# A change to a kernel

A Trainium2 kernel in raw Bass. Each change is traced through the code before it is run; then its result is given, and at the end why.

## The inputs

The reference program's inputs, by name, type and shape:

~~~text
L0_attn_x: float32 [4, 2048, 256]
L0_attn_Wq_down: float32 [256, 1024]
L0_attn_Wk_down: float32 [256, 1024]
L0_attn_Wv_down: float32 [256, 1024]
L0_attn_Wq_up_c: float32 [64, 8]
L0_attn_Wq_up_e: float32 [64, 8]
L0_attn_Wk_up_c: float32 [64, 8]
L0_attn_Wk_up_e: float32 [64, 8]
L0_attn_Wv_up: float32 [64, 16]
L0_attn_Wc: float32 [256, 256]
L0_ffn_Wr: float32 [256, 8]
L0_ffn_br: float32 [8]
L0_ffn_W1: float32 [8, 256, 512]
L0_ffn_b1: float32 [8, 512]
L0_ffn_W2: float32 [8, 512, 256]
L0_ffn_b2: float32 [8, 256]
~~~

## The kernel

This version passes the check below. Parts that the changes do not touch are left out, as marked.

~~~python
from contextlib import ExitStack
import concourse.bass as bass
from concourse import mybir
P = 128
B, T, C = 4, 2048, 256
H, L, DH = 16, 64, 16
DHE = DH // 2
E, F = 8, 512
EPS = 1e-5
TB = 512
TILES = TB // P
CH = T // TB
NB = B * CH
QT = T // P
CC = C // P
# ... lines 16 to 21 left out
PRIMED = 1
# ... lines 23 to 30 left out
class Steps:
    def __init__(self, engine, sem, base=0):
        self.engine, self.sem, self.base, self.n = engine, sem, base, 0
    def done(self, instruction):
        instruction.then_inc(self.sem, 1)
        self.n += 1
        self.engine.wait_ge(self.sem, self.base + self.n)
def layer_norm_stats(nc, steps, x, stats, mv, var, rstd, tmp, alone):
    for j in range(TILES):
        last = nc.vector.bn_stats(stats[:, j, :], x[:, j, :])
    steps.done(last)
    steps.engine.sem_inc(alone, 1)
    for j in range(TILES):
        last = nc.vector.bn_aggr(mv[:, j, :], stats[:, j, :])
    steps.done(last)
    steps.done(nc.vector.tensor_scalar(var[:, :], mv[:, :, 1], EPS, None, ALU.add))
    steps.done(nc.vector.tensor_scalar(tmp[:, :].bitcast(I32), var[:, :].bitcast(I32), 1, None,
                                       ALU.logical_shift_right))
    steps.done(nc.vector.tensor_scalar(rstd[:, :].bitcast(I32), tmp[:, :].bitcast(I32), -1.0, RSQRT_MAGIC,
                                       ALU.mult, ALU.add))
    for _ in range(3):
        steps.done(nc.vector.tensor_tensor(tmp[:, :], rstd[:, :], rstd[:, :], ALU.mult))
        steps.done(nc.vector.scalar_tensor_tensor(out=tmp[:, :], in0=tmp[:, :], scalar=-0.5, in1=var[:, :],
                                                  op0=ALU.mult, op1=ALU.mult))
        steps.done(nc.vector.scalar_tensor_tensor(out=rstd[:, :], in0=tmp[:, :], scalar=1.5, in1=rstd[:, :],
                                                  op0=ALU.add, op1=ALU.mult))
# ... lines 57 to 62 left out
def make_identity(nc, eng, ident, sem):
    nc.gpsimd.memset(ident[:, :], 0.0).then_inc(sem, 1)
    eng.wait_ge(sem, 1)
    nc.gpsimd.affine_select(out=ident[:, :], in_=ident[:, :], compare_op=ALU.not_equal, fill=1.0, base=0,
                            pattern=[[-1, P]], channel_multiplier=1).then_inc(sem, 1)
def project(nc, x, downs, ups, rope_cos, rope_sin, parts_dram, v_dram):
    NDOWN = 3
    with ExitStack() as ctx:
        def sb(name, shape, dt):
            return ctx.enter_context(nc.sbuf_tensor(name, shape, dt))
        def sem(name):
            return ctx.enter_context(nc.semaphore(name))
        def bank(name):
            return ctx.enter_context(nc.psum_tensor(name, [P, 512], F32))
        ident = sb("ident1", [P, P], F32)
# ... lines 78 to 87 left out
        stats = sb("stats", [P, TILES, 6], F32)
        mv = sb("mv", [P, TILES, 2], F32)
        var = sb("var", [P, TILES], F32)
        rstd = sb("rstd", [P, TILES], F32)
        tmp = sb("tmp", [P, TILES], F32)
        xt_hi = sb("xt_hi", [P, 2, CC, TB], F32R)
# ... lines 94 to 100 left out
        ps_t = [bank(f"ps_t{i}") for i in range(CC)]
# ... lines 102 to 114 left out
        x_in = [sem(f"x_in{u}") for u in range(2)]
        dve_step = sem("dve_step1")
        dve_alone = sem("dve_alone1")
        pool_alone = sem("pool_alone1")
        xn_made = sem("xn_made1")
# ... lines 120 to 140 left out
        def _(sp):
# ... lines 142 to 153 left out
            def load_x(n, u):
                sp.dma_start(xin[:, u, :, :], x_v[n, :, :, :]).then_inc(x_in[u], 16)
            def store(n, u):
                sp.wait_ge(part3_made, 4 * n + 4 + PRIMED)
                for i, (t, half) in enumerate(PROJ):
                    to = parts_dram[t, :, half, :, :, bass.ds(n * TB, TB)]
                    sp.dma_start(to.rearrange("s j h n -> (j h) s n"),
                                 parts[:, u, i, :, :]).then_inc(parts_out[u], 16)
                sp.wait_ge(v_copied, 2 * n + 2 + PRIMED)
                sp.dma_start(v_dram[:, :, bass.ds(n * TILES, TILES), :, :].rearrange("a p j h d -> p a (j h d)"),
                             v_out[:, u, :, :, :, :].rearrange("p a j h d -> p a (j h d)")).then_inc(v_stored[u], 16)
            for u in range(2):
                load_x(u, u)
            with sp.Fori(0, NB // 2 - 1) as k:
                for u in range(2):
                    store(2 * k + u, u)
                    sp.wait_ge(xn_made, 2 * k + u + 1)
# ... lines 171 to 173 left out
            for u in range(2):
                sp.wait_ge(parts_out[u], NB // 2 * 4 * 16 + 16 * PRIMED)
                sp.wait_ge(v_stored[u], NB // 2 * 16 + 16 * PRIMED)
        @block.gpsimd
        def _(pool):
# ... lines 179 to 181 left out
            make_identity(nc, pool, ident, ident_made)
# ... lines 183 to 186 left out
            with pool.Fori(0, B) as b:
                with pool.Fori(0, CH // 2) as c2:
                    for u in range(2):
                        n = (b * (CH // 2) + c2) * 2 + u
                        for i in range(2):
                            pool.wait_ge(swap_made, 2 * n + i + 1)
                            pool.sem_inc(pool_alone, 1)
                            nc.gpsimd.tensor_tensor(out=swapped[:, i, :], in0=swapped[:, i, :],
                                                    in1=sin[:, bass.ds((c2 * 2 + u) * TB, TB)],
                                                    op=ALU.mult).then_inc(sine_made, 1)
                        for i in range(4):
# ... lines 198 to 200 left out
                            nc.gpsimd.tensor_tensor(out=parts[:, u, i, 2, :], in0=rest[:, i, :],
                                                    in1=parts[:, u, i, 1, :],
                                                    op=ALU.subtract).then_inc(part3_made, 1)
        @block.scalar
        def _(act):
            act.sem_inc(raw_copied, PRIMED)
            act.sem_inc(v_copied, PRIMED)
            for g in range(NDOWN * 4):
                act.wait_ge(down_turned, g + 1)
                nc.scalar.copy(down_t[:, g // 4, 2 * (g % 4):2 * (g % 4) + 2, :].rearrange("p a n -> p (a n)"),
                               ps_p[g % 4][:, :]).then_inc(down_copied, 1)
            for m in range(NDOWN):
                act.wait_ge(folded, m + 1)
                nc.scalar.copy(w_hi[:, m, :, :].rearrange("p a n -> p (a n)"), ps_p[m][:, :]).then_inc(w_hi_made, 1)
            act.wait_ge(ones_set, 1)
            with act.Fori(0, NB // 2) as k:
                for u in range(2):
                    n = 2 * k + u
                    for a in range(CC):
                        act.wait_ge(xt_turned, CC * n + a + 1 + PRIMED)
                        nc.scalar.copy(xt_hi[:, u, a, :], ps_t[a][:, :]).then_inc(xt_hi_made, 1)
                    act.wait_ge(parts_out[u], k * (4 * 16) + 16 * PRIMED)
                    act.wait_ge(v_stored[u], k * 16 + 16 * PRIMED)
                    for i in range(2):
                        act.wait_ge(projected, 4 * n + i + 1)
                        nc.scalar.copy(parts[:, u, i, 0, :], ps_p[i][:, :]).then_inc(part1_made, 1)
                    act.wait_ge(raw_read, 2 * n + PRIMED)
                    for i in range(2):
                        act.wait_ge(projected, 4 * n + i + 3)
                        nc.scalar.copy(raw[:, i, :], ps_p[2 + i][:, :]).then_inc(raw_copied, 1)
                    for j in range(2):
                        act.wait_ge(v_projected, 2 * n + j + 1)
                        for s in range(2):
                            last = nc.scalar.copy(
                                v_out[:, u, :, 2 * j + s, :, 0:DH],
                                ps_v[j][:, s * C:(s + 1) * C].rearrange("p (a h d) -> p a h d", a=HG, h=GH))
                        last.then_inc(v_copied, 1)
                    for i in range(2):
                        act.wait_ge(turned_made, 2 * n + i + 1)
                        nc.scalar.copy(parts[:, u, 2 + i, 0, :], turned[:, i, :]).then_inc(part1_made, 1)
        @block.vector
        def _(dve):
            for s in (raw_read, plain_rest, xt_lo_made):
                dve.sem_inc(s, PRIMED)
            for m in range(NDOWN):
                dve.wait_ge(w_hi_made, m + 1)
                nc.vector.tensor_tensor(out=w_lo[:, m, :, :].rearrange("p a n -> p (a n)"), in0=ps_p[m][:, :],
                                        in1=w_hi[:, m, :, :].bitcast(F32).rearrange("p a n -> p (a n)"),
                                        op=ALU.subtract).then_inc(w_made, 1)
            dve.wait_ge(rope_in, 2 * 16)
            STEPS = LN_STEPS + 2
            with dve.Fori(0, B) as b:
                with dve.Fori(0, CH // 2) as c2:
                    for u in range(2):
                        k = b * (CH // 2) + c2
                        n = 2 * k + u
                        steps = Steps(dve, dve_step, n * STEPS)
                        dve.wait_ge(x_in[u], 16 * k + 16)
                        layer_norm_stats(nc, steps, xin[:, u, :, :], stats, mv, var, rstd, tmp, dve_alone)
                        dve.wait_ge(xt_turned, CC * n + PRIMED)
                        for j in range(TILES):
                            last = nc.vector.tensor_scalar(xn[:, u, j, :], xin[:, u, j, :], mv[:, j, 0:1],
                                                           rstd[:, j:j + 1], ALU.subtract, ALU.mult)
                        last.then_inc(xn_made, 1)
                        for a in range(CC):
                            dve.wait_ge(xt_hi_made, CC * n + a + 1)
                            nc.vector.tensor_tensor(out=xt_lo[:, u, a, :], in0=ps_t[a][:, :],
                                                    in1=xt_hi[:, u, a, :].bitcast(F32),
                                                    op=ALU.subtract).then_inc(xt_lo_made, 1)
                        dve.wait_ge(part3_made, 4 * n + PRIMED)
                        for i in range(2):
                            dve.wait_ge(part1_made, 4 * n + i + 1)
                            last = nc.vector.tensor_tensor(out=rest[:, i, :], in0=ps_p[i][:, :],
                                                           in1=parts[:, u, i, 0, :], op=ALU.subtract)
# ... lines 275 to 277 left out
                        for i in range(2):
                            dve.wait_ge(raw_copied, 2 * n + i + 1 + PRIMED)
                            dve.sem_inc(dve_alone, 1)
                            nc.vector.stream_shuffle(swapped[:, i, :], raw[:, i, :],
                                                     [j ^ H for j in range(32)]).then_inc(swap_made, 1)
                            nc.vector.tensor_tensor(out=turned[:, i, :], in0=raw[:, i, :],
                                                    in1=cos[:, bass.ds((c2 * 2 + u) * TB, TB)],
                                                    op=ALU.mult).then_inc(raw_read, 1)
                        for i in range(2):
                            dve.wait_ge(raw_read, 2 * n + i + 1 + PRIMED)
                            dve.wait_ge(sine_made, 2 * n + i + 1)
                            nc.vector.tensor_tensor(out=turned[:, i, :], in0=turned[:, i, :],
                                                    in1=swapped[:, i, :], op=ALU.add).then_inc(turned_made, 1)
                        for i in range(2):
                            dve.wait_ge(part1_made, 4 * n + i + 3)
                            steps.done(nc.vector.tensor_tensor(out=rest[:, 2 + i, :], in0=turned[:, i, :],
                                                               in1=parts[:, u, 2 + i, 0, :], op=ALU.subtract))
# ... lines 295 to 298 left out
        def _(pe):
# ... lines 300 to 302 left out
            for g in range(NDOWN * 4):
                if g >= 4:
                    pe.wait_ge(down_copied, g - 3)
                for s in range(2):
                    pair = 2 * (g % 4) + s
                    for a in range(CC):
                        at = s * C + a * P
                        last = nc.tensor.transpose(ps_p[g % 4][:, at:at + P],
                                                   down[:, g // 4, a, pair * P:(pair + 1) * P], ident[:, :])
# ... lines 312 to 314 left out
            for m in range(NDOWN):
                for a in range(CC):
                    for pair in range(HP):
                        to = ps_p[m][:, a * C:(a + 1) * C]
# ... lines 319 to 322 left out
                        last = nc.tensor.matmul(to, down_t[:, m, pair, a * P:(a + 1) * P],
# ... lines 324 to 326 left out
                                                skip_group_check=True)
                last.then_inc(folded, 1)
            pe.wait_ge(w_made, NDOWN)
            with pe.Fori(0, NB // 2) as k:
                for u in range(2):
                    n = 2 * k + u
                    pe.wait_ge(xn_made, n + 1)
                    pe.wait_ge(xt_lo_made, CC * n + PRIMED)
                    for a in range(CC):
                        for j in range(TILES):
                            last = nc.tensor.transpose(ps_t[a][:, j * P:(j + 1) * P],
                                                       xn[:, u, j, a * P:(a + 1) * P], ident[:, :])
                        last.then_inc(xt_turned, 1)
                    pe.wait_ge(xt_lo_made, CC * n + CC + PRIMED)
                    for i, (m, half) in enumerate(PROJ):
                        pe.wait_ge(plain_rest if i < 2 else raw_copied, 2 * n + PRIMED)
                        for a in range(CC):
                            cols = slice(half * P, (half + 1) * P)
                            last = three_products(nc, ps_p[i][:, :],
                                                  (w_hi[:, m, a, cols], w_lo[:, m, a, cols]),
                                                  (xt_hi[:, u, a, :], xt_lo[:, u, a, :]), a == 0, a == CC - 1)
                        last.then_inc(projected, 1)
                    pe.wait_ge(v_copied, 2 * n + PRIMED)
                    for j in range(TILES):
                        for a in range(CC):
                            cols = slice(j * P, (j + 1) * P)
                            last = three_products(nc, ps_v[j // 2][:, (j % 2) * C:(j % 2 + 1) * C],
                                                  (xt_hi[:, u, a, cols], xt_lo[:, u, a, cols]),
# ... lines 355 to 365 left out
    steps = [(c, kt) for c in range(CH) for kt in range((c + 1) * TILES)]
# ... lines 367 to 432 left out
def attend(nc, parts_dram, v_dram, minus_dram, y_dram):
    STEPS, PLAN, EARLY_PIECES, LATE_AHEAD, width = attention_plan()
    NSTEP = len(STEPS)
    NITEM = 2 * NSTEP
# ... lines 437 to 439 left out
    assert NRING % RING == 0 and NSTEP % 4 == 0
# ... lines 441 to 444 left out
    with ExitStack() as ctx:
        def sb(name, shape, dt):
            return ctx.enter_context(nc.sbuf_tensor(name, shape, dt))
        def sem(name):
            return ctx.enter_context(nc.semaphore(name))
# ... lines 450 to 456 left out
        ident = sb("ident2", [P, P], F32)
# ... lines 458 to 482 left out
        pe_alone = sem("pe_alone2")
        dve_alone = sem("dve_alone2")
# ... lines 485 to 490 left out
        dve_step = sem("dve_step2")
        block = ctx.enter_context(nc.Block())
        def windows(eng, body):
            with eng.Fori(0, NG // 2 - 1) as k:
# ... lines 495 to 498 left out
        def plan_of(last):
            ring = 0
            for e in PLAN:
                if last and (e[0] == "max" and e[4] or e[0] in ("chain", "turn_max") and not e[1]):
                    continue
                yield e, ring
                ring += PLACES.get(e[0], 0)
        @block.sync
        def _(sp):
# ... lines 508 to 510 left out
            def load(g, u):
                b, hg = g // HG, g % HG
                at = 0
                for i in range(PARTS):
                    n = PARTS - i
                    q_rows, k_rows = (parts_dram[t, :, :, :, bass.ds(hg * GH, GH), bass.ds(b * T, T)]
                                      for t in range(2))
                    for _ in range(n):
                        sp.dma_start(q_st[at:at + DH, u, :, :],
                                     q_rows[i].rearrange("f j h n -> (f j) h n")).then_inc(loaded, 16)
                        at += DH
                    sp.dma_start(k_st[at - n * DH:at, u, :, :],
                                 k_rows[0:n].rearrange("s f j h n -> (s f j) h n")).then_inc(loaded, 16)
                sp.dma_start(v_sb[:, u, :, :, :].rearrange("p k h d -> p (k h d)"),
                             v_dram[hg, :, bass.ds(b * QT, QT), :, :].rearrange("p k h d -> p (k h d)")
                             ).then_inc(loaded, 16)
# ... lines 527 to 533 left out
            load(0, 0)
            sp.wait_ge(piece_taken, NEARLY + RING * PRIMED)
            place_minus(0, False, 1)
            def body(w, u, last):
                if not last:
                    sp.wait_ge(summed, NSTEP * w + 4 * PRIMED)
                    load(w + 1, 1 - u)
                for e, ring in plan_of(last):
# ... lines 542 to 544 left out
                    elif e[0] == "turn_out":
                        c = e[1]
                        sp.wait_ge(piece_taken, RING0 + NRING * w + ring + 1 + RING * PRIMED)
                        to = y_dram[bass.ds((w // HG) * T + c * TB, TB), bass.ds((w % HG) * (GH * DH), GH * DH)]
# ... lines 549 to 555 left out
        def _(pool):
            make_identity(nc, pool, ident, ident_made)
# ... lines 558 to 580 left out
        def _(act):
            act.sem_inc(exp_made, 2 * PRIMED)
            act.sem_inc(out_copied, PRIMED)
            def body(w, u, last):
                for e, _ in plan_of(last):
                    if e[0] == "scores":
# ... lines 587 to 590 left out
                        if pair == 0:
                            act.wait_ge(summed, NSTEP * w + s + PRIMED)
# ... lines 593 to 596 left out
                    elif e[0] == "sum" and STEPS[e[1]][1] == (STEPS[e[1]][0] + 1) * TILES - 1:
                        s = e[1]
                        act.wait_ge(summed, NSTEP * w + s + 1 + 4 * PRIMED)
                        nc.scalar.copy(out_sb[:, STEPS[s][0] % 2, :], ps_o[:, :]).then_inc(out_copied, 1)
            windows(act, body)
        @block.vector
        def _(dve):
# ... lines 604 to 607 left out
            nc.vector.tensor_copy(ident_bf[:, :], ident[:, :]).then_inc(ident_bf_made, 1)
            dve.wait_ge(causal_made, 2)
            dve.wait_ge(maxes_clear, 1)
            def take(e, parity):
# ... lines 612 to 617 left out
                return nc.vector.tensor_tensor_reduce(junk[:, parity, 0:w], bank[:, 0:w], causal[:, TB - w:TB], 1.0, NEG,
                                                      ALU.add, ALU.max, to)
            def split_minus(steps, late):
# ... lines 621 to 625 left out
                steps.done(nc.vector.tensor_tensor(out=rest, in0=m, in1=parts[0], op=ALU.subtract))
                steps.done(nc.vector.tensor_copy(parts[1], rest))
                nc.vector.tensor_tensor(out=parts[2], in0=rest, in1=parts[1], op=ALU.subtract).then_inc(minus_made, 1)
# ... lines 629 to 636 left out
            steps = Steps(dve, dve_step)
# ... lines 638 to 643 left out
            def body(w, u, last):
                steps = Steps(dve, dve_step, CHAIN_STEPS + 2 * CHAIN_STEPS * w)
                for e, ring in plan_of(last):
                    n = RING0 + NRING * w + ring
                    bank = ps_m[(RING0 + ring) % RING]
                    if e[0] == "max":
                        dve.wait_ge(piece_made, n + 1)
                        if e[3] == e[1] // TILES:
                            dve.sem_inc(dve_alone, 1)
# ... lines 653 to 661 left out
                    elif e[0] == "turn_out":
# ... lines 663 to 668 left out
                        nc.vector.tensor_tensor(out=y_sb[:, c % 2, :, :, :], in0=src[:, :, :, 0:DH],
                                                in1=rec[:, c % 2, :, :].unsqueeze(3).broadcast_to([P, TILES, GH, DH]),
                                                op=ALU.mult).then_inc(piece_taken, 1)
            windows(dve, body)
        @block.tensor
        def _(pe):
# ... lines 675 to 682 left out
            def turn_max(bank, late):
                n = GH * (QT - EARLY if late else EARLY)
                for part in range(PARTS):
                    last = nc.tensor.transpose(bank[:, :].bitcast(BF16)[0:n, part * P:(part + 1) * P],
                                               minus_parts[:, part, 0:n], ident_bf[:, :])
# ... lines 688 to 698 left out
            def body(w, u, last):
                ahead = False
                for e, ring in plan_of(last):
# ... lines 702 to 718 left out
                    elif e[0] == "sum":
# ... lines 720 to 728 left out
                        for h in range(GH):
                            mm = nc.tensor.matmul(ps_o[32 * h:32 * h + VW, lo:TB], v_sb[:, u, kt, h, :],
                                                  prob[:, s % 4, h, lo:TB], start=(kt == 0),
                                                  stop=(r == TILES - 1), skip_group_check=True)
                        mm.then_inc(summed, 1)
                    elif e[0] == "turn_out":
# ... lines 735 to 737 left out
                        pe.sem_inc(pe_alone, 1)
                        for j in range(TILES):
                            mm = nc.tensor.transpose(bank[:, j * P:(j + 1) * P],
                                                     out_sb[:, c % 2, j * P:(j + 1) * P], ident[:, :])
# ... lines 742 to 745 left out
                            ahead = True
                        pe.wait_ge(piece_taken, n + 1)
                        piece(e, bank, 1 - u if e[4] else u).then_inc(piece_made, 1)
                    elif e[0] == "turn_max":
                        pe.wait_ge(minus_made, 2 * w + (2 if e[1] else 3))
                        pe.wait_ge(piece_taken, n + 1)
                        pe.sem_inc(pe_alone, 1)
                        turn_max(bank, e[1]).then_inc(piece_made, PLACES["turn_max"])
            windows(pe, body)
WCH = 512
W_PER_LOOP = 2
def mix(nc, x, y_dram, wc, wr, br, w1, w2, w_sb, logits, xt_dram, x1_dram):
    w_hi, w_lo = w_sb
    with ExitStack() as ctx:
        def sb(name, shape, dt):
            return ctx.enter_context(nc.sbuf_tensor(name, shape, dt))
        def sem(name):
            return ctx.enter_context(nc.semaphore(name))
        def bank(name):
            return ctx.enter_context(nc.psum_tensor(name, [P, 512], F32))
        ident = sb("ident3", [P, P], F32)
        wc_sb = sb("wc_sb", [P, CC, C], F32)
        wr_sb = sb("wr_sb", [P, CC, E], F32)
        br_sb = sb("br_sb", [E, 1], F32)
        raw = sb("w_raw", [P, 2 * W_PER_LOOP, WCH], F32)
        y_in = sb("y_in", [P, 2, TILES, C], F32)
        x_in = sb("x_in", [P, 2, TILES, C], F32)
        yt = sb("yt", [P, 1, CC, TB], F32)
        stats = sb("stats3", [P, TILES, 6], F32)
        mv = sb("mv3", [P, TILES, 2], F32)
        var = sb("var3", [P, TILES], F32)
        rstd = sb("rstd3", [P, TILES], F32)
        tmp = sb("tmp3", [P, TILES], F32)
        xt = sb("xt", [P, 1, CC, TB], F32)
        xt_hi = sb("xt_hi3", [P, 1, CC, TB], F32R)
        xt_lo = sb("xt_lo3", [P, 1, CC, TB], F32R)
        by_expert = sb("by_expert", [E, TB], F32)
        ps_t = [bank(f"ps_yt{i}") for i in range(CC)]
        ps_x = [bank(f"ps_x{i}") for i in range(2)]
        ps_u = [bank(f"ps_u{i}") for i in range(CC)]
        ps_r = bank("ps_r")
        ps_l = bank("ps_l")
        ident_made = sem("ident_made3")
        weights_in = sem("weights_in3")
        y_loaded = [sem(f"y_loaded{u}") for u in range(2)]
        raw_in = sem("raw_in")
        w_hi_made = sem("w_hi_made3")
        w_lo_made = sem("w_lo_made3")
        y_turned = sem("y_turned")
        yt_made = sem("yt_made")
        mixed = sem("mixed")
        x1_made = sem("x1_made")
        dve_step = sem("dve_step3")
        dve_alone = sem("dve_alone3")
        sp_alone = sem("sp_alone3")
        pool_alone = sem("pool_alone3")
        pe_alone = sem("pe_alone3")
# ... lines 803 to 809 stand in the diff
        by_expert_made = sem("by_expert_made")
        logits_turned = sem("logits_turned")
        logits_made = sem("logits_made")
        x1_stored = sem("x1_stored")
        xt_stored = sem("xt_stored")
        x_v = x.rearrange("b (c j p) d -> (b c) p j d", p=P, j=TILES)
        y_v = y_dram.rearrange("(n j p) d -> n p j d", p=P, j=TILES)
        x1_v = x1_dram.rearrange("(n j p) d -> n p j d", p=P, j=TILES)
# ... lines 818 to 823 stand in the diff
            sp.sem_inc(xt_stored, 32 * PRIMED)
            sp.dma_start(wc_sb[:, :, :], wc.rearrange("(a p) n -> p a n", p=P)).then_inc(weights_in, 16)
            sp.dma_start(wr_sb[:, :, :], wr.rearrange("(a p) n -> p a n", p=P)).then_inc(weights_in, 16)
            sp.dma_start(br_sb[:, :], br.rearrange("(e a) -> e a", a=1)).then_inc(weights_in, 16)
            def load(n, u):
                sp.dma_start(y_in[:, u, :, :], y_v[n, :, :, :]).then_inc(y_loaded[u], 16)
                sp.dma_start(x_in[:, u, :, :], x_v[n, :, :, :]).then_inc(y_loaded[u], 16)
            def load_weights(k):
                sp.wait_ge(w_lo_made, 2 * W_PER_LOOP * k + PRIMED)
                sp.sem_inc(sp_alone, 1)
                for i in range(W_PER_LOOP):
# ... lines 835 to 867 stand in the diff
                    chunk = W_PER_LOOP * k + (i % W_PER_LOOP) + (i // W_PER_LOOP) * (NB // 2 * W_PER_LOOP)
                    pool.wait_ge(raw_in, 16 * 2 * W_PER_LOOP * (k + 1))
                    pool.sem_inc(pool_alone, 1)
                    nc.gpsimd.tensor_copy(w_hi[:, bass.ds(chunk, 1), :].rearrange("p a n -> p (a n)"),
                                          raw[:, i, :]).then_inc(w_hi_made, 1)
                    pool.wait_ge(w_hi_made, 2 * W_PER_LOOP * k + i + 1)
                    pool.sem_inc(pool_alone, 1)
                    nc.gpsimd.tensor_tensor(
                        out=w_lo[:, bass.ds(chunk, 1), :].rearrange("p a n -> p (a n)"), in0=raw[:, i, :],
                        in1=w_hi[:, bass.ds(chunk, 1), :].bitcast(F32).rearrange("p a n -> p (a n)"),
                        op=ALU.subtract).then_inc(w_lo_made, 1)
                for u in range(2):
                    n = 2 * k + u
                    for i in range(W_PER_LOOP):
                        split(W_PER_LOOP * u + i)
                    for a in range(CC):
                        pool.wait_ge(hi_made, CC * n + a + 1)
                        nc.gpsimd.tensor_tensor(out=xt_lo[:, 0, a, :], in0=xt[:, 0, a, :],
                                                in1=xt_hi[:, 0, a, :].bitcast(F32),
                                                op=ALU.subtract).then_inc(lo_made, 1)
# ... lines 888 to 980 stand in the diff
    HALF = NB // 2 * W_PER_LOOP
    with ExitStack() as ctx:
        def sb(name, shape, dt):
            return ctx.enter_context(nc.sbuf_tensor(name, shape, dt))
        def sem(name):
            return ctx.enter_context(nc.semaphore(name))
        b1_sb = sb("b1_sb", [P, E, FO], F32)
        b2_sb = sb("b2_sb", [P, E, C], F32)
        rank = sb("rank", [P, E], F32)
        hot = [sb(f"hot{i}", [P, NB * TILES, E], F32) for i in range(2)]
        score = sb("score", [P, NB * TILES, E], F32)
        rest = sb("rest4", [P, NB * TILES, E], F32)
        best = [sb(f"best{i}", [P, NB * TILES], F32) for i in range(2)]
        top = sb("top", [P, NB * TILES], F32)
        ratio = sb("ratio", [P, NB * TILES], F32)
        share = [sb(f"share{i}", [P, NB * TILES], F32) for i in range(2)]
        gates = sb("gates", [P, NB * TILES, E], F32)
        gate = sb("gate", [P, 2, TILES, E], F32)
        xt_hi = sb("xt_hi4", [P, 2, CC, TB], F32R)
        xt_lo = sb("xt_lo4", [P, 2, CC, TB], F32R)
        acc = sb("acc", [P, 2, TILES, C], F32)
        h = sb("h", [P, 2, TB], F32)
        h_hi = sb("h_hi", [P, 2, TB], F32R)
        h_lo = sb("h_lo", [P, 2, TB], F32R)
        ps_h = [ctx.enter_context(nc.psum_tensor(f"ps_h{i}", [P, 512], F32)) for i in range(2)]
        ps_y = [ctx.enter_context(nc.psum_tensor(f"ps_y{i}", [P, 512], F32)) for i in range(4)]
        biases_in = sem("biases_in")
        block_in = [sem(f"block_in{u}") for u in range(2)]
        rank_set = sem("rank_set")
        gate_step = sem("gate_step")
        distance_made = sem("distance_made")
        ratio_made = sem("ratio_made")
        gate_copied = sem("gate_copied")
        h_psum = sem("h_psum")
        h_made = sem("h_made")
        lo_made = sem("lo_made4")
        y_complete = sem("y_complete")
        acc_step = sem("acc_step")
        sp_alone = sem("sp_alone4")
        out_stored = [sem(f"out_stored{u}") for u in range(2)]
        out_v = out.rearrange("b (c j p) d -> (b c) p j d", p=P, j=TILES)
        x1_v = x1_dram.rearrange("(n j p) d -> n p j d", p=P, j=TILES)
        LAYERS = [(e, f) for e in range(E) for f in range(FO)]
        NL = len(LAYERS)
        GATHER = 2 * TILES
        ACCS = GATHER * E
        block = ctx.enter_context(nc.Block())
        @block.sync
        def _(sp):
            def load(n, u):
                sp.dma_start(xt_hi[:, u, :, :].bitcast(F32), xt_dram[0, n, :, :, :]).then_inc(block_in[u], 16)
                sp.dma_start(xt_lo[:, u, :, :].bitcast(F32), xt_dram[1, n, :, :, :]).then_inc(block_in[u], 16)
                sp.dma_start(acc[:, u, :, :], x1_v[n, :, :, :]).then_inc(block_in[u], 16)
            def store(n, u, k):
                sp.wait_ge(acc_step, ACCS * n + ACCS + 2 * GATHER)
                sp.sem_inc(sp_alone, 1)
                sp.dma_start(out_v[n, :, :, :], acc[:, u, :, :]).then_inc(out_stored[u], 16)
            load(0, 0)
# ... lines 1039 to 1041 left out
            sp.dma_start(b2_sb[:, :, :].rearrange("p e c -> p (e c)"),
                         b2.rearrange("(a e) c -> a (e c)", a=1).broadcast_to([P, E * C])).then_inc(biases_in, 16)
            load(1, 1)
            with sp.Fori(0, NB // 2 - 1) as k:
                for u in range(2):
                    store(2 * k + u, u, k)
                    sp.wait_ge(out_stored[u], 16 * (k + 1))
                    sp.sem_inc(sp_alone, 1)
                    load(2 * k + 2 + u, u)
            for u in range(2):
                store(NB - 2 + u, u, NB // 2 - 1)
            for u in range(2):
                sp.wait_ge(out_stored[u], 16 * NB // 2)
        @block.scalar
        def _(act):
# ... lines 1057 to 1060 left out
            with act.Fori(0, NB // 2) as k:
                for u in range(2):
                    n = 2 * k + u
                    for i, (e, f) in enumerate(LAYERS):
                        act.wait_ge(lo_made, NL * n + i - 1 + 2 * PRIMED)
                        act.wait_ge(h_psum, NL * n + i + 1)
                        nc.scalar.activation(h_hi[:, i % 2, :], ps_h[i % 2][:, :], ACT.Relu,
                                             bias=b1_sb[:, e, f:f + 1])
                        nc.scalar.activation(h[:, i % 2, :], ps_h[i % 2][:, :], ACT.Relu,
                                             bias=b1_sb[:, e, f:f + 1]).then_inc(h_made, 1)
        @block.vector
        def _(dve):
            dve.sem_inc(lo_made, 2 * PRIMED)
            dve.sem_inc(acc_step, 2 * GATHER)
            steps = Steps(dve, gate_step)
            for e in range(E):
                last = nc.vector.memset(rank[:, e:e + 1], float(E - e))
            steps.done(last)
            tokens = [P, NB * TILES, E]
            for i in range(2):
                values = logits if i == 0 else rest
# ... lines 1082 to 1085 left out
                steps.done(nc.vector.tensor_tensor(out=score[:, :, :], in0=score[:, :, :],
                                                   in1=rank[:, :].unsqueeze(1).broadcast_to(tokens), op=ALU.mult))
# ... lines 1088 to 1091 left out
                if i == 0:
                    steps.done(nc.vector.scalar_tensor_tensor(out=rest[:, :, :], in0=hot[0][:, :, :], scalar=NEG,
                                                              in1=logits[:, :, :], op0=ALU.mult, op1=ALU.add))
            nc.vector.tensor_tensor(out=ratio[:, :], in0=best[1][:, :], in1=best[0][:, :],
                                    op=ALU.subtract).then_inc(distance_made, 1)
            dve.wait_ge(ratio_made, 1)
            steps.done(nc.vector.tensor_scalar(share[1][:, :], ratio[:, :], 1.0, None, ALU.add))
            steps.done(nc.vector.reciprocal(share[0][:, :], share[1][:, :]))
            steps.done(nc.vector.tensor_tensor(out=share[1][:, :], in0=ratio[:, :], in1=share[0][:, :], op=ALU.mult))
            for i in range(2):
                steps.done(nc.vector.tensor_tensor(out=hot[i][:, :, :], in0=hot[i][:, :, :],
                                                   in1=share[i][:, :].unsqueeze(2).broadcast_to(tokens),
                                                   op=ALU.mult))
            steps.done(nc.vector.tensor_tensor(out=gates[:, :, :], in0=hot[0][:, :, :], in1=hot[1][:, :, :],
                                               op=ALU.add))
            dve.wait_ge(biases_in, 32)
            with dve.Fori(0, NB // 2) as k:
                for u in range(2):
# ... lines 1110 to 1112 left out
                    nc.vector.tensor_copy(gate[:, u, :, :],
                                          gates[:, bass.ds(n * TILES, TILES), :]).then_inc(gate_copied, 1)
                    def gather(e, m):
                        for product in range(2):
                            for j in range(TILES):
                                if m >= TILES:
                                    dve.wait_ge(acc_step, ACCS * n + m - TILES + 1 + 2 * GATHER)
                                src = (b2_sb[:, e, :] if product == 0 else
                                       ps_y[2 * (e % 2) + j // 2][:, (j % 2) * C:(j % 2 + 1) * C])
                                if product == 1 and j % 2 == 0:
                                    dve.wait_ge(y_complete, E * n + e + 1)
                                last = nc.vector.scalar_tensor_tensor(
                                    out=acc[:, u, j, :], in0=src, scalar=gate[:, u, j, e:e + 1],
                                    in1=acc[:, u, j, :], op0=ALU.mult, op1=ALU.add)
# ... lines 1127 to 1129 left out
                    for i, (e, f) in enumerate(LAYERS):
# ... lines 1131 to 1133 left out
                        nc.vector.tensor_tensor(out=h_lo[:, i % 2, :], in0=h[:, i % 2, :],
                                                in1=h_hi[:, i % 2, :].bitcast(F32),
                                                op=ALU.subtract).then_inc(lo_made, 1)
                        if f == 0 and e > 0:
                            m = gather(e - 1, m)
                    m = gather(E - 1, m)
                    assert m == ACCS
        @block.tensor
        def _(pe):
            def first_layer(n, u, i):
                e, f = LAYERS[i]
                pe.wait_ge(h_made, NL * n + i - 1 + 2 * PRIMED)
                for a in range(CC):
                    cols = slice(f * P, (f + 1) * P)
                    last = three_products(nc, ps_h[i % 2][:, :],
                                          (w_hi[:, e * CC + a, cols], w_lo[:, e * CC + a, cols]),
                                          (xt_hi[:, u, a, :], xt_lo[:, u, a, :]), a == 0, a == CC - 1)
                last.then_inc(h_psum, 1)
            def second_layer(n, i):
                e, f = LAYERS[i]
                pe.wait_ge(lo_made, NL * n + i + 1 + 2 * PRIMED)
# ... lines 1155 to 1157 left out
                cols = slice((f % 2) * C, (f % 2 + 1) * C)
                for j in range(TILES):
                    rows = slice(j * P, (j + 1) * P)
                    last = three_products(nc, ps_y[2 * (e % 2) + j // 2][:, (j % 2) * C:(j % 2 + 1) * C],
# ... lines 1162 to 1166 left out
            with pe.Fori(0, NB // 2) as k:
# ... lines 1168 to 1175 left out
def transformer_block(nc, w, out):
# ... lines 1177 to 1180 left out
    y_dram = nc.dram_tensor("y_dram", (B * T, C), F32).ap()
# ... lines 1182 to 1185 left out
    xt_dram = nc.dram_tensor("xt_dram", (2, NB, P, CC, TB), F32).ap()
    x1_dram = nc.dram_tensor("x1_dram", (B * T, C), F32).ap()
    with ExitStack() as ctx:
        w_sb = [ctx.enter_context(nc.sbuf_tensor(f"experts_{half}", [P, 2 * E * F * C // (P * WCH), WCH], F32R))
                for half in ("hi", "lo")]
        logits = ctx.enter_context(nc.sbuf_tensor("logits", [P, NB * TILES, E], F32))
        mix(nc, w["L0_attn_x"], y_dram, w["L0_attn_Wc"], w["L0_ffn_Wr"], w["L0_ffn_br"], w["L0_ffn_W1"],
            w["L0_ffn_W2"], w_sb, logits, xt_dram, x1_dram)
        experts(nc, w_sb, logits, w["L0_ffn_b1"], w["L0_ffn_b2"], xt_dram, x1_dram, out)
# ... lines 1195 to 1197 left out
def kernel(**inputs):
# ... lines 1199 to 1210 left out
    out = nc.dram_tensor("out_0", (B, T, C), F32, kind="ExternalOutput").ap()
# ... lines 1212 to 1214 left out
~~~

## The check

Each version is built for the chip and then run in the instruction-level simulator with its race detector on. The run must end, and the outputs must be finite and agree with the reference within bounds. A version can fail by a data race, a semaphore race, a deadlock, NaN or inf, wrong values, a read of memory that it has not written, or a refusal by the build. The simulator fills memory that was never written with NaN and refuses most reads of bytes that still belong to an earlier tile. The race detector takes semaphore waits and drains, with what follows from them, as order. Queue order serves between TensorE's matmuls and transposes, except in the row-tile case below; on another engine it does not order a compute instruction's write after an earlier compute instruction's read, whatever the distance. It also counts as data races, when nothing orders them, two engines on one PSUM bank and 32-partition quadrant, reads included; two matmuls from different row tiles of one tiling mode into one bank and quadrant; and two Pool instructions in which different Q7 cores both read or both write the same 16 partitions, the cores being counted from each operand's start partition. A wait on an engine's compute instruction covers its earlier compute instructions. Most reads of SBUF or PSUM bytes last written under another tensor's name are refused, padding included.

## Change 1, to the kernel above

~~~diff
--- before.py
+++ after.py
@@ -803,7 +803,6 @@
         xn_made = sem("xn_made3")
         xn_turned = sem("xn_turned")
         xt_made = sem("xt_made")
-        xt_free = sem("xt_free")
         hi_made = sem("hi_made3")
         lo_made = sem("lo_made3")
         routed = sem("routed")
@@ -818,6 +817,16 @@
         w1_v = w1.rearrange("e (a p) f -> (e a) p f", p=P)
         w2_v = w2.rearrange("e (a o p) c -> (e a) p o c", p=P, o=WCH // C)
         block = ctx.enter_context(nc.Block())
+        def pipeline(eng, first, second):
+            first(0, 0, 0)
+            with eng.Fori(0, NB // 2 - 1) as k:
+                first(2 * k + 1, 1, k)
+                second(2 * k, 0, k)
+                first(2 * k + 2, 0, k + 1)
+                second(2 * k + 1, 1, k)
+            first(NB - 1, 1, NB // 2 - 1)
+            second(NB - 2, 0, NB // 2 - 1)
+            second(NB - 1, 1, NB // 2 - 1)
         @block.sync
         def _(sp):
             sp.sem_inc(x1_stored, 16 * PRIMED)
@@ -835,33 +844,46 @@
                     sp.dma_start(raw[:, i, :], w1_v[W_PER_LOOP * k + i, :, :]).then_inc(raw_in, 16)
                     sp.dma_start(raw[:, W_PER_LOOP + i, :].rearrange("p (o c) -> p o c", c=C),
                                  w2_v[W_PER_LOOP * k + i, :, :, :]).then_inc(raw_in, 16)
-            def store(n, u):
+            def store_x1(n, u):
                 sp.wait_ge(x1_made, 2 * n + 2)
                 sp.sem_inc(sp_alone, 1)
                 sp.dma_start(x1_v[n, :, :, :], x_in[:, u, :, :]).then_inc(x1_stored, 16)
-                sp.wait_ge(lo_made, CC * n + CC)
+            def store_xt(n):
+                sp.wait_ge(lo_made, CC * n + CC + PRIMED)
                 sp.sem_inc(sp_alone, 1)
                 sp.dma_start(xt_dram[0, n, :, :, :], xt_hi[:, 0, :, :].bitcast(F32)).then_inc(xt_stored, 16)
                 sp.dma_start(xt_dram[1, n, :, :, :], xt_lo[:, 0, :, :].bitcast(F32)).then_inc(xt_stored, 16)
+            def turn_over(n, u):
+                store_x1(n, u)
+                sp.wait_ge(x1_stored, 16 * (n + 1) + 16 * PRIMED)
+                sp.sem_inc(sp_alone, 1)
+                sp.wait_ge(xn_turned, CC * (n + 1))
+                sp.sem_inc(sp_alone, 1)
+                load(n + 2, u)
             for u in range(2):
                 load(u, u)
-            with sp.Fori(0, NB // 2 - 1) as k:
+            load_weights(0)
+            turn_over(0, 0)
+            with sp.Fori(1, NB // 2 - 1) as k:
+                turn_over(2 * k - 1, 1)
+                store_xt(2 * k - 2)
                 load_weights(k)
-                for u in range(2):
-                    store(2 * k + u, u)
-                    sp.wait_ge(x1_stored, 16 * (2 * k + u + 1) + 16 * PRIMED)
-                    sp.sem_inc(sp_alone, 1)
-                    sp.wait_ge(xn_turned, CC * (2 * k + u + 1))
-                    sp.sem_inc(sp_alone, 1)
-                    load(2 * k + 2 + u, u)
+                turn_over(2 * k, 0)
+                store_xt(2 * k - 1)
+            turn_over(NB - 3, 1)
+            store_xt(NB - 4)
             load_weights(NB // 2 - 1)
-            for u in range(2):
-                store(NB - 2 + u, u)
+            store_x1(NB - 2, 0)
+            store_xt(NB - 3)
+            store_x1(NB - 1, 1)
+            store_xt(NB - 2)
+            store_xt(NB - 1)
             sp.wait_ge(x1_stored, 16 * (NB + PRIMED))
             sp.wait_ge(xt_stored, 32 * (NB + PRIMED))
         @block.gpsimd
         def _(pool):
             pool.sem_inc(w_lo_made, PRIMED)
+            pool.sem_inc(lo_made, PRIMED)
             make_identity(nc, pool, ident, ident_made)
             with pool.Fori(0, NB // 2) as k:
                 def split(i):
@@ -888,93 +910,90 @@
         @block.scalar
         def _(act):
             act.wait_ge(weights_in, 3 * 16)
-            with act.Fori(0, NB // 2) as k:
-                for u in range(2):
-                    n = 2 * k + u
-                    for a in range(CC):
-                        act.wait_ge(y_turned, CC * n + a + 1)
-                        nc.scalar.copy(yt[:, 0, a, :], ps_t[a][:, :]).then_inc(yt_made, 1)
-                    for a in range(CC):
-                        act.wait_ge(xn_turned, CC * n + a + 1)
-                        if a == 0:
-                            act.wait_ge(xt_free, n + PRIMED)
-                        nc.scalar.copy(xt[:, 0, a, :], ps_u[a][:, :]).then_inc(xt_made, 1)
-                    act.wait_ge(routed, n + 1)
-                    nc.scalar.activation(by_expert[:, :], ps_r[0:E, :], ACT.Identity,
-                                         bias=br_sb[:, 0:1]).then_inc(by_expert_made, 1)
+            def first(n, u, k):
+                for a in range(CC):
+                    act.wait_ge(y_turned, CC * n + a + 1)
+                    nc.scalar.copy(yt[:, 0, a, :], ps_t[a][:, :]).then_inc(yt_made, 1)
+            def second(n, u, k):
+                act.wait_ge(lo_made, CC * n + PRIMED)
+                for a in range(CC):
+                    act.wait_ge(xn_turned, CC * n + a + 1)
+                    nc.scalar.copy(xt[:, 0, a, :], ps_u[a][:, :]).then_inc(xt_made, 1)
+                act.wait_ge(routed, n + 1)
+                nc.scalar.activation(by_expert[:, :], ps_r[0:E, :], ACT.Identity,
+                                     bias=br_sb[:, 0:1]).then_inc(by_expert_made, 1)
+            pipeline(act, first, second)
         @block.vector
         def _(dve):
             NSTEP = LN_STEPS
             dve.sem_inc(logits_made, PRIMED)
-            dve.sem_inc(xt_free, PRIMED)
-            with dve.Fori(0, NB // 2) as k:
-                for u in range(2):
-                    n = 2 * k + u
-                    steps = Steps(dve, dve_step, n * NSTEP)
-                    dve.wait_ge(y_loaded[u], 32 * (k + 1))
-                    for i in range(2):
-                        dve.wait_ge(mixed, 2 * n + i + 1)
-                        part = x_in[:, u, 2 * i:2 * i + 2, :].rearrange("p j d -> p (j d)")
-                        last = nc.vector.tensor_tensor(out=part, in0=ps_x[i][:, :], in1=part, op=ALU.add)
-                        last.then_inc(x1_made, 1)
-                    dve.wait_ge(x1_made, 2 * n + 2)
-                    dve.sem_inc(dve_alone, 1)
-                    layer_norm_stats(nc, steps, x_in[:, u, :, :], stats, mv, var, rstd, tmp, dve_alone)
-                    for j in range(TILES):
-                        last = nc.vector.tensor_scalar(y_in[:, u, j, :], x_in[:, u, j, :], mv[:, j, 0:1],
-                                                       rstd[:, j:j + 1], ALU.subtract, ALU.mult)
-                    last.then_inc(xn_made, 1)
-                    dve.wait_ge(xt_stored, 32 * n + 32 * PRIMED)
-                    for a in range(CC):
-                        dve.wait_ge(xt_made, CC * n + a + 1)
-                        nc.vector.tensor_copy(xt_hi[:, 0, a, :], xt[:, 0, a, :]).then_inc(hi_made, 1)
-                    dve.wait_ge(logits_turned, n + 1)
-                    nc.vector.tensor_copy(logits[:, bass.ds(n * TILES, TILES), :],
-                                          ps_l[:, 0:TILES * E].rearrange("p (j e) -> p j e", e=E)
-                                          ).then_inc(logits_made, 1)
-                    dve.wait_ge(lo_made, CC * n + CC)
-                    dve.sem_inc(xt_free, 1)
+            def first(n, u, k):
+                steps = Steps(dve, dve_step, n * NSTEP)
+                dve.wait_ge(y_loaded[u], 32 * (k + 1))
+                for i in range(2):
+                    dve.wait_ge(mixed, 2 * n + i + 1)
+                    part = x_in[:, u, 2 * i:2 * i + 2, :].rearrange("p j d -> p (j d)")
+                    nc.vector.tensor_tensor(out=part, in0=ps_x[i][:, :], in1=part, op=ALU.add).then_inc(x1_made, 1)
+                dve.wait_ge(x1_made, 2 * n + 2)
+                dve.sem_inc(dve_alone, 1)
+                layer_norm_stats(nc, steps, x_in[:, u, :, :], stats, mv, var, rstd, tmp, dve_alone)
+                for j in range(TILES):
+                    last = nc.vector.tensor_scalar(y_in[:, u, j, :], x_in[:, u, j, :], mv[:, j, 0:1],
+                                                   rstd[:, j:j + 1], ALU.subtract, ALU.mult)
+                last.then_inc(xn_made, 1)
+                dve.wait_ge(xn_made, n + 1)
+                dve.sem_inc(dve_alone, 1)
+            def second(n, u, k):
+                dve.wait_ge(xt_stored, 32 * n + 32 * PRIMED)
+                for a in range(CC):
+                    dve.wait_ge(xt_made, CC * n + a + 1)
+                    nc.vector.tensor_copy(xt_hi[:, 0, a, :], xt[:, 0, a, :]).then_inc(hi_made, 1)
+                dve.wait_ge(logits_turned, n + 1)
+                nc.vector.tensor_copy(logits[:, bass.ds(n * TILES, TILES), :],
+                                      ps_l[:, 0:TILES * E].rearrange("p (j e) -> p j e", e=E)
+                                      ).then_inc(logits_made, 1)
+            pipeline(dve, first, second)
         @block.tensor
         def _(pe):
             pe.wait_ge(ident_made, 2)
             pe.wait_ge(weights_in, 3 * 16)
-            with pe.Fori(0, NB // 2) as k:
-                for u in range(2):
-                    n = 2 * k + u
-                    pe.wait_ge(y_loaded[u], 32 * (k + 1))
+            def turn(banks, u):
+                for a in range(CC):
+                    for j in range(TILES):
+                        last = nc.tensor.transpose(banks[a][:, j * P:(j + 1) * P],
+                                                   y_in[:, u, j, a * P:(a + 1) * P], ident[:, :])
+                    yield last
+            def first(n, u, k):
+                pe.wait_ge(y_loaded[u], 32 * (k + 1))
+                for last in turn(ps_t, u):
+                    last.then_inc(y_turned, 1)
+                pe.wait_ge(yt_made, CC * n + CC)
+                for j in range(TILES):
                     for a in range(CC):
-                        for j in range(TILES):
-                            last = nc.tensor.transpose(ps_t[a][:, j * P:(j + 1) * P],
-                                                       y_in[:, u, j, a * P:(a + 1) * P], ident[:, :])
-                        last.then_inc(y_turned, 1)
-                    pe.wait_ge(yt_made, CC * n + CC)
-                    for j in range(TILES):
-                        for a in range(CC):
-                            last = nc.tensor.matmul(ps_x[j // 2][:, (j % 2) * C:(j % 2 + 1) * C],
-                                                    yt[:, 0, a, j * P:(j + 1) * P], wc_sb[:, a, :],
-                                                    start=(j % 2 == 0 and a == 0), stop=(a == CC - 1),
-                                                    skip_group_check=True)
-                        if j % 2:
-                            last.then_inc(mixed, 1)
-                    pe.wait_ge(xn_made, n + 1)
-                    for a in range(CC):
-                        for j in range(TILES):
-                            last = nc.tensor.transpose(ps_u[a][:, j * P:(j + 1) * P],
-                                                       y_in[:, u, j, a * P:(a + 1) * P], ident[:, :])
-                        last.then_inc(xn_turned, 1)
-                    pe.wait_ge(xt_made, CC * n + CC)
-                    for a in range(CC):
-                        last = nc.tensor.matmul(ps_r[0:E, :], wr_sb[:, a, :], xt[:, 0, a, :],
-                                                start=(a == 0), stop=(a == CC - 1))
-                    last.then_inc(routed, 1)
-                    pe.wait_ge(by_expert_made, n + 1)
-                    pe.sem_inc(pe_alone, 1)
-                    pe.wait_ge(logits_made, n + PRIMED)
-                    pe.sem_inc(pe_alone, 1)
-                    for j in range(TILES):
-                        last = nc.tensor.transpose(ps_l[:, j * E:(j + 1) * E], by_expert[:, j * P:(j + 1) * P],
-                                                   ident[0:E, 0:E])
-                    last.then_inc(logits_turned, 1)
+                        last = nc.tensor.matmul(ps_x[j // 2][:, (j % 2) * C:(j % 2 + 1) * C],
+                                                yt[:, 0, a, j * P:(j + 1) * P], wc_sb[:, a, :],
+                                                start=(j % 2 == 0 and a == 0), stop=(a == CC - 1),
+                                                skip_group_check=True)
+                    if j % 2:
+                        last.then_inc(mixed, 1)
+            def second(n, u, k):
+                pe.wait_ge(xn_made, n + 1)
+                for last in turn(ps_u, u):
+                    last.then_inc(xn_turned, 1)
+                pe.wait_ge(xt_made, CC * n + CC)
+                for a in range(CC):
+                    last = nc.tensor.matmul(ps_r[0:E, :], wr_sb[:, a, :], xt[:, 0, a, :],
+                                            start=(a == 0), stop=(a == CC - 1))
+                last.then_inc(routed, 1)
+                pe.wait_ge(by_expert_made, n + 1)
+                pe.sem_inc(pe_alone, 1)
+                pe.wait_ge(logits_made, n + PRIMED)
+                pe.sem_inc(pe_alone, 1)
+                for j in range(TILES):
+                    last = nc.tensor.transpose(ps_l[:, j * E:(j + 1) * E], by_expert[:, j * P:(j + 1) * P],
+                                               ident[0:E, 0:E])
+                last.then_inc(logits_turned, 1)
+            pipeline(pe, first, second)
 def experts(nc, w_sb, logits, b1, b2, xt_dram, x1_dram, out):
     w_hi, w_lo = w_sb
     FO = F // P
~~~

### Trace

1. Hunks, in order (NB = 16, CC = 2, TILES = 4, W_PER_LOOP = 2).
 - Semaphores: `xt_free` goes.
 - `pipeline(eng, first, second)` is new. It issues f0, then for k = 0..6: f(2k+1), s(2k), f(2k+2), s(2k+1), and then f15, s14, s15.
 - SP: `store` is split into `store_x1` and `store_xt`, `turn_over` is new, and the loop becomes `Fori(1, 7)` with a peeled head and tail. It touches `x_in`, `y_in`, `raw`, `xt_hi`, `xt_lo`, `x1_stored`, `xt_stored`.
 - Pool: `lo_made` is primed by 1.
 - ACT: `first` copies `ps_t` to `yt`; `second` copies `ps_u` to `xt` and makes `by_expert`. Its wait on `xt_free` becomes a wait on `lo_made`.
 - DVE: `first` does the residual from `ps_x`, the norm and `xn_made`; `second` makes `xt_hi` and `logits`. A wait on `xn_made` is added, and the closing `lo_made` wait and `xt_free` increment go.
 - PE: `first` does the `y_in` turns into `ps_t` and the mix into `ps_x`; `second` turns into `ps_u`, then `ps_r`, then `ps_l`.

2. Pipeline indices. k=0 gives f1, s0, f2, s1; k=3 gives f7, s6, f8, s7; k=6 gives f13, s12, f14, s13; the tail gives f15, s14, s15. Every n from 0 to 15 occurs once in each role. The k argument gives `y_loaded[u] >= 32 * (k + 1)`: f2 passes k+1 = 1, so 64, the second pair of loads into slot 0. f15 passes 7, so 256 = 8 pairs. The counts are right.

3. SP order. The head is load 0, load 1, `load_weights(0)`, `turn_over(0,0)` (loads 2). k=1: `turn_over(1)` loads 3, `store_xt(0)`, `load_weights(1)`, `turn_over(2)` loads 4, `store_xt(1)`. k=6 ends with `turn_over(12)` loading 14 and `store_xt(11)`. The tail is `turn_over(13)` loading 15, `store_xt(12)`, `load_weights(7)`, x1 14, xt 13, x1 15, xt 14, xt 15. All 16 of each are stored, so the final waits 16*17 and 32*17 can be met.

4. Can this order lock up? `turn_over(0)` needs `xn_turned >= 2`, from PE s0, which sits behind PE f1; f1 needs only load 1. PE f2 needs load 2, which needs only s0's turns. DVE s1 waits `xt_stored >= 64`, from `store_xt(0)`, which follows `turn_over(1)`. That needs `xn_turned >= 4`, from the start of PE s1, which waits `xn_made >= 2`, from DVE f1, before DVE s1. Pool for n=2 needs `load_weights(1)`, which needs `w_lo_made >= 5`: the four splits of pool trip 0, behind only lo(0). No cycle appears. At the end `load_weights(7)` waits 29 = 28+1, from trips 0..6, whose last splits come before lo(13) and after lo(12); `store_xt(12)` is already past. It closes.

5. `xt` without `xt_free`. ACT s(n) waits `lo_made >= 2n + 1`: the priming 1 plus 2n subtractions, so lo(n-1) has finished. Those waited on `hi_made`, so DVE's read of `xt` for n-1 is done too. PE's read of it in the routing product is covered by ACT's own `act.wait_ge(routed, n + 1)` in s(n-1). The overwrite is ordered. `store_xt(n)` now waits 2n + 2 + 1, consistent with the priming.

6. `xt_hi` and `xt_lo`. DVE s(n) waits `xt_stored >= 32n + 32`: the primed 32 and n full stores. Store n+1 needs lo(n+1), which needs DVE s(n+1), so increments of a later pair cannot fill the count. Pool writes `xt_lo` only after `hi_made` of that block, and so after the same store wait. It closes.

7. `y_in` and `x_in` slots. `turn_over(n,u)` waits for the x1 store and for `xn_turned >= 2(n+1)`. The latter follows `xn_made` of n, hence DVE's last reads of `x_in` and writes of `y_in`, and covers PE's last read of `y_in`. The reload is safe. DVE's write of `y_in` follows `mixed`, which stands after the first turns in PE's order; the Trainium skill's TensorE page has matmuls start and complete in program order.

8. DVE's own scratch: `stats`, `mv`, `rstd` of f(n+1) would overwrite what the normalisation of n reads. `dve.wait_ge(xn_made, n + 1)` ends each `first`, so those reads have completed. It closes.

9. `ps_t` and `yt`. PE f1 writes `ps_t` after `pe.wait_ge(yt_made, CC * n + CC)` of f0, which follows ACT's reads. ACT f1 overwrites `yt` after `y_turned >= 3`, from a turn standing behind the f0 mix on PE, in completion order. Both close.

10. `ps_x`: two banks, with no slot by u. The writer is PE `first`: `nc.tensor.matmul(ps_x[j // 2][...]...)`. The reader is DVE `first`: `nc.vector.tensor_tensor(out=part, in0=ps_x[i][:, :], in1=part, op=ALU.add).then_inc(x1_made, 1)`. What holds PE f1's write behind DVE f0's read? PE issues f0 and then f1 directly. The waits between the two mixes are `pe.wait_ge(y_loaded[1], 32)` and `pe.wait_ge(yt_made, 4)`. `load(1, 1)` is issued by SP at the start with no wait. `yt_made` 3 and 4 come from ACT f1, which waits only on `y_turned` from PE. Neither path passes through a DVE instruction. PE's first wait on `xn_made` is in s0, after f1's mix. DVE f0 meanwhile waits on `mixed >= 1` and 2, which lets it start but does not hold PE back.

11. A middle trip, in case only the prologue is open: f7 on PE (k=3) follows f6, s5. s5 waits `xn_made >= 6`, which covers DVE f0..f5, not f6. Its `logits_made >= 5 + 1` covers DVE s4, and DVE's order is f5, s4, f6. `xt_made >= 12` comes from ACT s5, which waits `lo_made >= 11`, so lo(4), again from DVE s4. `y_loaded[1]` for 7 comes from `turn_over(5)`, which needs `x1_made >= 12`, so DVE f5. Nothing reaches DVE f6's reads of `ps_x`, so f7's mix is unordered with them as well. The old order had `pe.wait_ge(xn_made, n + 1)` of block n ahead of the mix of n+1; in the new order that wait comes after it.

12. Remaining banks: `ps_u` in s(n) follows `xt_made >= 2n` from s(n-1). `ps_r` follows `by_expert_made`, and `ps_l` follows `logits_made >= n + 1`. `by_expert` is rewritten after `routed`, which stands behind the previous turns on PE. These close. Tensors and shapes are unchanged, and the new block indices stay between 0 and 15, so nothing is there for the build to refuse.

13. Weighing: one fault is found. PE's mix of n+1 writes `ps_x[0]` and `ps_x[1]` with no order after VectorE's read of block n. It is a write after read on the same bytes, and two engines on one bank and quadrant; the Trainium skill's PSUM page says such accesses need a semaphore by bank and quadrant. The detector judges by waits, so timing does not rescue it, and it appears already at n = 0 and 1. Wrong values could only follow from the same fault. The forecast is a data race on `ps_x`.

Verdict before the run: it fails with a data race (chance of passing: 4 in 100).

### Result

The version failed with a data race.

~~~text
PsumBankConflict: PSUM bank conflict (core 0): PE WRITE(ps_x0) and the earlier DVE READ(ps_x0) both use PSUM bank 2, partitions 0-31, and nothing orders them: the earlier instruction is DVE instruction #4551 and engine PE is only synchronized with DVE instructions through #4550.
Prior Instruction I-10517 : DVE TensorTensor wait:S[mixed]>=1 out=[dt.float32@x_in_set:[[2048, 128], [1, 512]]] in=[dt.float32@ps_x0_set:[[512, 128], [1, 512]], dt.float32@x_in_set:[[2048, 128], [1, 512]]] op=AluOpType.add  update:S[x1_made]++1
Current Instruction I-10909 :  PE Matmult wait:S[yt_made]>=R[PE_tmp_10906] out=[dt.float32@ps_x0_set:[[512, 128], [1, 256]]] in=[dt.float32@wc_sb_set:[[512, 128], [1, 256]], dt.float32@yt_set:[[1024, 128], [1, 128]]] start_tensor_calc=True stop_tensor_calc=False tile_size=(128, 128) tile_position=(0, 0) 
~~~

## Trying a fix

Steps 10 and 11 found this fault. The message's Matmult I-10909, waiting only on `yt_made`, is PE's mix in `first` writing `ps_x0`; TensorTensor I-10517, waiting on `mixed` >= 1, is DVE's unfinished residual read, #4551, while PE knows DVE only through #4550.

~~~diff
--- before.py
+++ after.py
@@ -977,4 +977,5 @@
                     if j % 2:
                         last.then_inc(mixed, 1)
+                pe.wait_ge(x1_made, 2 * n + 2)
             def second(n, u, k):
                 pe.wait_ge(xn_made, n + 1)
~~~

`x1_made` reaches 2n + 2 only after both residual additions of block n, so the next mix follows both reads of `ps_x`. The mix of n + 1 still precedes the second half of n. The risk is a deadlock, but DVE's additions need only this block's mix and load and DVE's earlier second half, all fed by work before the new wait. No count changes. Left-out lines and a hidden second fault are the remaining doubt. Chance of passing: 90 in 100.

The patched version passed the check.

The pass confirms that the missing wait was the fault in the simulator; the patched version was not run on a chip. The patch cures it but over-orders: PE's `second` of the block before, and the next turns into `ps_t`, now wait for DVE's additions. A wait just before the next mix would suffice. "unfinished" is false: the message says unordered. "need only" is false: DVE's previous `first` also precedes.

## Why change 1 failed

The deciding rule is that two engines may not touch one PSUM bank and quadrant unordered; the message and the Trainium skill's PSUM page give it. In the passing kernel, `pe.wait_ge(xn_made, n + 1)` stood before the mix of n+1; `pipeline` moves it behind that mix. The page says hardware neither arbitrates nor stalls, so an overlap harms a chip too; whether timing overlaps there is not run.

The trace in hindsight. The forecast was right, and by the real cause: step 10 found the missing wait for blocks 0 and 1. The message does not number the blocks, but its wait on `mixed` >= 1 is that of block 0's first addition. Step 11's later trip is consistent with the code but not run.

Step 4: "`f1` needs only load 1" is false; it also waits `yt_made` >= 4 from ACT. "load 2, which needs only s0's turns" is false; `turn_over(0, 0)` also waits `x1_made` >= 2 and `x1_stored` >= 32. Neither adds a cycle.

Step 8: `stats` among "what the normalisation of n reads" is false; `bn_aggr` reads it, and the normalisation reads `mv` and `rstd`.

The patched version's pass supports the closures of steps 4 to 9 and 12 in the simulator only, and with PE held to the added wait.

To carry over. When a software pipeline moves a consumer wait behind the next block's work, list each buffer and PSUM bank that both blocks use, and find the wait, direct or through other engines, that orders the next write after another engine's last read of the block before.
